# A change to a kernel

A Trainium2 kernel in raw Bass. Each change is traced through the code before it is run; then its result is given, and at the end why.

## The inputs

From the reference program:

~~~python
kernel_name = 'mk_xattn_ffn_d4_seqx_r8_f1ecb8'
~~~

The reference program's inputs, by name, type and shape:

~~~text
x: float32 [16, 64, 512]
ctx_4096: float32 [16, 64, 512]
L0_xattn_Wq: float32 [64, 64]
L0_xattn_bq: float32 [64]
L0_xattn_Wk: float32 [64, 64]
L0_xattn_bk: float32 [64]
L0_xattn_Wv: float32 [64, 64]
L0_xattn_bv: float32 [64]
L0_xattn_Wo: float32 [64, 64]
L0_xattn_bo: float32 [64]
L0_ffn_w_gate: float32 [256, 512]
L0_ffn_s_wgate: float32 [256]
L0_ffn_w_up: float32 [256, 512]
L0_ffn_s_wup: float32 [256]
L0_ffn_w_down: float32 [512, 256]
L0_ffn_s_wdown: float32 [512]
L0_ffn_inv_gate: float32 [512]
L0_ffn_inv_up: float32 [512]
L0_ffn_inv_inter: float32 [256]
L1_xattn_Wq: float32 [512, 4096]
L1_xattn_Wk: float32 [512, 1024]
L1_xattn_Wv: float32 [512, 1024]
L1_xattn_Wo: float32 [4096, 512]
L1_xattn_q_norm_w: float32 [128]
L1_xattn_k_norm_w: float32 [128]
L1_ffn_weight: float32 [512, 512]
L1_ffn_bias: float32 [512]
L2_xattn_Wq: float32 [512, 512]
L2_xattn_Wk: float32 [512, 128]
L2_xattn_Wv: float32 [512, 128]
L2_xattn_Wo: float32 [512, 512]
L2_ffn_A: float32 [64, 16, 512]
L2_ffn_B: float32 [64, 512, 16]
L2_ffn_Wr: float32 [64, 512]
L3_xattn_Wq: float32 [1536, 512]
L3_xattn_Wk: float32 [384, 512]
L3_xattn_Wv: float32 [384, 512]
L3_xattn_Wo: float32 [512, 1536]
L3_ffn_weight_q3: int32 [8192, 32]
L3_ffn_weight_ranges: float16 [8192, 2]
L3_ffn_bias: float16 [512]
~~~

## The kernel

This version passes the check below. Parts that the changes do not touch are left out, as marked.

~~~python
from contextlib import ExitStack
import numpy as np
import concourse.bass as bass
from concourse import mybir
F32 = mybir.dt.float32
F32R = mybir.dt.float32r
BF16 = mybir.dt.bfloat16
F16 = mybir.dt.float16
I32 = mybir.dt.int32
ALU = mybir.AluOpType
ACT = mybir.ActivationFunctionType
AX = mybir.AxisListType.X
ADD, SUB, MUL, MAX, MIN = ALU.add, ALU.subtract, ALU.mult, ALU.max, ALU.min
NT = 8
# ... lines 15 to 18 left out
BIG = 31448
def view(ap, offset, dims):
    return bass.AP(tensor=ap.tensor, offset=ap.offset + offset, ap=[list(ap.ap[0])] + [list(d) for d in dims])
# ... lines 22 to 25 left out
def pipeline(starts, stages, first=()):
    at = {s: i for i, s in enumerate(starts)}
# ... lines 28 to 40 left out
def stage_order():
# ... lines 42 to 83 left out
    f3 = ["f3_stats", "f3_rows", "f3_turn", "f3_mm"]
# ... lines 85 to 92 left out
    for _ in range(3):
        first, second = next(att0), next(att1)
# ... lines 95 to 130 left out
def psum_uses(stage, i):
# ... lines 132 to 175 left out
        return [(0, (3,)), (1, (4,))]
# ... lines 177 to 186 stand in the diff
        return [("p", (6 + i % 2,))]
# ... lines 188 to 194 left out
        self.bank, self.n = bank, n
# ... lines 196 to 204 left out
PSUM = psum_table()
def layer_norms():
    stats, rows = {}, {}
# ... lines 208 to 222 left out
class Gate:
    def __init__(self, e, own):
        self.e, self.own, self.n, self.met = e, own, 0, {}
    def wait_ge(self, sem, value):
        if value > self.met.get(sem.name, 0):
            self.e.wait_ge(sem, value)
            self.met[sem.name] = value
    def mark(self, ins):
        self.n += 1
        ins.then_inc(self.own, 1)
class PoolGate(Gate):
# ... lines 234 to 236 left out
    def to(self, sem):
        self.sent[sem.name] = self.sent.get(sem.name, 0) + 1
        self.last = sem, self.sent[sem.name]
        return sem, 1
class Signals:
    pass
def build_program(nc, d, out):
    ctx = ExitStack()
    with ctx:
        def sb(name, shape, dt=F32):
            return ctx.enter_context(nc.sbuf_tensor(name, shape, dt))
        def sem(name):
            return ctx.enter_context(nc.semaphore(name))
        S = Signals()
        full = [sem(f"bank{b}_full") for b in range(8)]
        free = [sem(f"bank{b}_free") for b in range(8)]
        for use in PSUM.values():
            use.full, use.free = full[use.bank], free[use.bank]
        S.dve, S.act, S.pool = sem("dve_step"), sem("act_step"), sem("pool_step")
        S.mv, S.rstd, S.xn = sem("ln_stats"), sem("ln_rstd"), sem("ln_rows")
        S.zero, S.zp, S.two = sem("dve_constants"), sem("pool_constants"), sem("l0_wo_masked")
        S.cp, S.qx, S.band = sem("l0_windows"), sem("l0_q_masked"), sem("l0_band")
        S.exp0, S.rc0, S.pn0 = sem("l0_exp"), sem("l0_reciprocal"), sem("l0_probs")
        S.mg, S.qs, S.qg, S.qu = sem("f0_smoothed"), sem("f0_step"), sem("f0_q_gate"), sem("f0_q_up")
        S.sg, S.sx, S.it, S.mi, S.qi = (sem("f0_gate"), sem("f0_exp"), sem("f0_inter"), sem("f0_inter_smoothed"),
                                        sem("f0_q_inter"))
        S.x0f, S.cth, S.ctl = sem("f0_x"), sem("ctx_high"), sem("ctx_low")
# ... lines 264 to 270 stand in the diff
        S.kx, S.e2, S.r2, S.p2 = sem("l2_k_masked"), sem("l2_exp"), sem("l2_reciprocal"), sem("l2_probs")
        S.nm, S.g2, S.w3f = sem("f2_max"), sem("f2_exp"), sem("f3_weight")
        D = Signals()
        D.x = [sem(f"d_row{t}") for t in range(NT)]
        D.cn = [sem(f"d_cn{k}") for k in range(2)]
        D.ident, D.nw, D.w0, D.f0, D.ct = sem("d_ident"), sem("d_nw"), sem("d_w0"), sem("d_f0"), sem("d_ct")
        D.wq1, D.wo1, D.kv1, D.w2q, D.mk = sem("d_wq1"), sem("d_wo1"), sem("d_kv1"), sem("d_w2q"), sem("d_masks")
        D.f1, D.x2, D.wb, D.w2o, D.f2, D.x3 = (sem("d_f1"), sem("d_x2"), sem("d_wb"), sem("d_w2o"), sem("d_f2"),
                                               sem("d_x3"))
        D.wo3, D.w3, D.f3, D.out = sem("d_wo3"), sem("d_w3"), sem("d_f3"), sem("d_out")
        banks = [ctx.enter_context(nc.psum_tensor(f"pb{i}", [128, 1024], F32)) for i in range(4)]
        def bank(use):
            return banks[use.bank // 2][:, 512 * (use.bank % 2):512 * (use.bank % 2) + 512]
# ... lines 284 to 296 left out
        CXf = [sb(n, [128, 8192])[:, :] for n in ("CXhf", "CXlf")]
        cT, LT = CXf[1], CXf[0]
        R0 = 0
        R1, RF, RW = R0 + 7224, R0 + 19512, R0 + 28376
        with ExitStack() as places:
            here = [0]
            def at(name, lo, n, dt=F32R):
                if lo > here[0]:
                    places.enter_context(nc.sbuf_tensor(f"before_{name}", [128, lo - here[0]], F32))
                here[0] = lo + n
                return places.enter_context(nc.sbuf_tensor(name, [128, n], dt))[:, :]
            woh, wol = at("woh", R1, 2048), at("wol", R1 + 2048, 2048)
            oh, ol = at("oh", R1 + 4096, 1024), at("ol", R1 + 5120, 1024)
            wqh, wql = at("wqh", R1 + 6144, 2048), at("wql", R1 + 8192, 2048)
            wkh, wkl = at("wkh", R1 + 10240, 1024), at("wkl", R1 + 11264, 1024)
            w2h, w2l = at("w2h", R0 + 27288, 1024), at("w2l", RW + 2048, 1024)
        with ExitStack() as places:
            here = [0]
# ... lines 315 to 322 stand in the diff
            w3fh, w3fl = at("w3fh", R0 + 12384, 2048), at("w3fl", R0 + 14432, 2048)
        big = sb("big", [128, BIG])
        def carve(lo, hi):
            pos = [lo]
# ... lines 327 to 333 left out
        def slots(al, n, size, dt=F32):
# ... lines 335 to 349 left out
        def q2_rows(b, rp):
            lo = (b % 2 * 2 + rp) * 2048 + b // 2 * 256 + 64
# ... lines 352 to 376 left out
        wq1, w1 = al(2048), al(1024)
        wo1 = [big[:, R1 + 2048:R1 + 4096]] + [big[:, RF:RF + 2048]] * 7
# ... lines 379 to 390 left out
        w2q, w2kv = al(2048).rearrange("p (c r n) -> p c r n", c=4, r=4), al(1024)
# ... lines 392 to 408 left out
        al = carve(R0, R0 + 8192)
        K3a, V3 = al(2048), al(6144).rearrange("p (b n) -> p b n", b=16)
        Q3 = carve(R0 + 9784, R0 + 11832)(2048)
# ... lines 412 to 418 stand in the diff
        E3, PT3 = slots(al, 2, 512), slots(al, 2, 512)
        b3h, b3 = al(512, F16), al(512)
        q3 = big[:, R0 + 14432:R0 + 16480].bitcast(I32)
        w3f = q3.bitcast(F32)
# ... lines 423 to 433 stand in the diff
        l2_done = PSUM["l2_c", 7, "p"]
        f2_done = PSUM["f2_o", 7, "p"]
        kv3_done = PSUM["l3_kv", 7, "v15"]
        def project_use(j):
            return PSUM["l1_d", j, "p"] if j < 64 else PSUM["l3_c", j - 64, "p"]
        def cn_place(t):
            return CPt[t % 2], D.cn[t % 2], 16 * (t // 2 + 1)
        def xn_user(kind, t):
            if kind == "l0":
                return PSUM["l0_project", 4 * t, "q"]
# ... lines 444 to 450 stand in the diff
                p = PSUM[kind + "_turn", t, "p"]
                xb = xn[:, XN[kind, t] % 2, :]
                on.wait_ge(S.xn, ROWS[kind, t] + 1)
# ... lines 454 to 629 left out
            def weigh(p, turned, hd, v_of, pt):
                on.wait_ge(turned.free, turned.n + 1)
                on.wait_ge(p.free, p.n)
                for s in range(2):
# ... lines 634 to 647 stand in the diff
                turn_probs(PSUM["l1_t", i, "p"], i, E1[i % 2])
            def l1_v(i):
                on.wait_ge(S.v, i + 1)
                weigh(PSUM["l1_v", i, "p"], PSUM["l1_t", i, "p"], 128, lambda s: v1[i % 4][:, s * 128:s * 128 + 128],
                      PT1[i % 2])
            def l1_d(i):
                n = weight_turn(i)
                if n is not None:
                    on.wait_ge(S.mx4, n + 1)
# ... lines 657 to 663 stand in the diff
            def f1_mm(t):
                p, turned, w = PSUM["f1_mm", t, "p"], PSUM["f1_turn", t, "p"], PSUM["l1_d", 34, "w4"]
# ... lines 666 to 668 left out
                x3 = quarters(xT4[t % 2])
# ... lines 670 to 672 left out
            def l2_kv(k):
                hf, which = divmod(k, 2)
                p = PSUM["l2_kv", k, "p"]
                on.wait_ge(S.w2l, 2)
# ... lines 677 to 783 left out
            def l3_kv(i):
                g = i // 2
                lt_ready("l3", 2 * g)
# ... lines 787 to 799 stand in the diff
                else:
                    on.wait_ge(S.w3kl, 6)
                    for b in range(4 * g, 4 * g + 4):
                        p = PSUM["l3_kv", i, f"v{b}"]
# ... lines 804 to 811 left out
            def l3_q(i):
                h, t = divmod(i, NT)
                if t % 4:
                    return
# ... lines 816 to 840 stand in the diff
                        c0 = (2 * (t % 4) + s) * 256 + k * 128
                        a = pe.matmul(bank(p)[:, (2 * s + k) * 128:(2 * s + k) * 128 + 128], Q3[0:96, c0:c0 + 128],
                                      k3_rows(2 * t + s, h), start=(s + k == 0),
# ... lines 844 to 847 left out
            def l3_v(i):
                h, t = divmod(i, NT)
                for b in (14, 15):
                    v3 = PSUM["l3_kv", 7, f"v{b}"]
                    on.wait_ge(v3.free, v3.n + 1)
# ... lines 853 to 860 stand in the diff
                on.wait_ge(S.f3l, 4)
# ... lines 862 to 869 left out
            do = dict(begin=begin, l0_project=l0_project, l0_scores=l0_scores, l0_turn=l0_turn, l0_weigh=l0_weigh,
# ... lines 871 to 874 left out
                      l3_v=l3_v, l3_c=l3_c, f3_mm=f3_mm)
# ... lines 876 to 880 left out
        def vector_program(v):
# ... lines 882 to 899 left out
            def rows(kind, t):
                n = STATS[kind, t]
                x_ready(kind, t)
                on.wait_ge(S.rstd, n + 1)
                if kind == "f0":
                    dst = xb0
                    on.wait_ge(S.mg, 2 * t)
                else:
                    k = XN[kind, t]
                    dst = xn[:, k % 2, :]
                    if k >= 2 and XN_AT[k - 2][0] == "f1":
                        on.wait_ge(S.mx4, 4 + XN_AT[k - 2][1] + 1)
                    elif k >= 2:
                        user = xn_user(*XN_AT[k - 2])
                        on.wait_ge(user.full, user.n + 1)
                v.tensor_scalar(dst, X[:, t, :], mv[:, n % 4, 0:1], rs[:, n % 4, :], SUB, MUL).then_inc(S.xn, 1)
# ... lines 916 to 924 left out
            def turn(kind, t):
                p, old = PSUM[kind + "_turn", t, "p"], None
                on.wait_ge(S.xh, SPLIT[kind, t] + 1)
                if kind == "l3":
                    old = PSUM["l2_s", 2 * t + 1, 1]
                elif kind == "f3":
                    old = PSUM[lt_user(kind, t)]
# ... lines 932 to 942 stand in the diff
                ex, top = s_[:, 0:16], s_[:, 16:32]
                on.mark(v.tensor_reduce(am, s3, AX, MAX, apply_absolute_value=True))
# ... lines 945 to 967 left out
                v.scalar_tensor_tensor(q4[n % 2].rearrange("p (g n) -> p g n", g=16), bc(top, 32), -1.0, r3_,
                                       MUL, MAX).then_inc(S.mx4, 1)
# ... lines 970 to 1021 left out
            def f0_gate(t):
# ... lines 1023 to 1029 left out
                v.scalar_tensor_tensor(g0, bank(p)[:, 0:256], s_[:, 1:2], sgw, MUL, MUL).then_inc(S.sg, 1)
                v.scalar_tensor_tensor(u0, bank(p)[:, 256:512], s_[:, 4:5], suw, MUL, MUL).then_inc(p.free, 1)
# ... lines 1032 to 1049 left out
            def f0_down(t):
                p, s_ = PSUM["f0_down", t, "p"], s0[t % 6]
                on.wait_ge(p.full, p.n + 1)
                v.scalar_tensor_tensor(xg0, bank(p), s_[:, 7:8], sdw, MUL, MUL).then_inc(p.free, 1)
# ... lines 1054 to 1070 stand in the diff
                on.wait_ge(S.rr, i + 1)
                if i >= 2:
                    turned = PSUM["l1_b", i - 2, "q"]
                    on.wait_ge(turned.full, turned.n + 1)
                v.tensor_tensor(quarters(qn[i % 2]), quarters(bank(p)),
                                bc(rr[i % 2][:, 0:4], 128), MUL).then_inc(p.free, 1)
# ... lines 1077 to 1079 left out
                    on.wait_ge(turned.full, turned.n + 1)
                v.tensor_tensor(kn[i % 2].rearrange("p (g n) -> p g n", g=2),
# ... lines 1082 to 1088 stand in the diff
                p, k = PSUM["l1_b", i, "q"], PSUM["l1_b", i, "k"]
                if i >= 2:
# ... lines 1091 to 1097 left out
                v.tensor_scalar(KT[i % 2], bank(k)[:, 0:256], wk_, None, MUL).then_inc(k.free, 1)
# ... lines 1099 to 1102 left out
                v.tensor_reduce(m[j % 2], quarters(bank(p)), AX, MAX, negate=True).then_inc(S.m, 1)
            def row_reciprocal(p, j, z, r):
# ... lines 1105 to 1128 stand in the diff
            def f1_norm(t):
                rows("f1", t)
# ... lines 1131 to 1136 left out
            def l2_a(b):
# ... lines 1138 to 1144 left out
                v.tensor_tensor(VX[b % 5], bank(p)[:, 0:128], M2, MUL).then_inc(p.free, 1)
# ... lines 1146 to 1203 left out
            def f2_h(t):
# ... lines 1205 to 1208 left out
                for n in range(2):
                    p = PSUM["f2_h", t, n]
                    on.wait_ge(p.full, p.n + 1)
                    v.tensor_tensor(hg[:, n * 512:n * 512 + 512].rearrange("p (g k) -> p g k", g=32),
                                    bank(p).rearrange("p (g k) -> p g k", g=32),
                                    bc(g5[t % 2][:, 32 * n:32 * n + 32], 16), MUL).then_inc(p.free, 1)
# ... lines 1215 to 1248 stand in the diff
                    c = slice(512 * j, 512 * j + 512)
                    v.tensor_tensor(w3fl[:, c], w3f[:, c], w3fh[:, c].bitcast(F32), SUB).then_inc(S.f3l, 1)
# ... lines 1251 to 1272 left out
        def scalar_program(a):
            on = Gate(a, S.act)
            def turn(kind, t):
# ... lines 1276 to 1279 left out
                if (kind, t) in SPLIT:
# ... lines 1281 to 1291 stand in the diff
                    a.dma_start(dst, d[name]).then_inc(D.w0, 16)
# ... lines 1293 to 1296 left out
                a.copy(bandb[0:16], band[0:16]).then_inc(S.band, 1)
            def l0_project(u):
# ... lines 1299 to 1306 left out
                a.copy(VW[u % 4], bank(p)).then_inc(p.free, 1)
            def q_and_k(u, t):
# ... lines 1309 to 1312 left out
                a.activation(qs[t % 2], bank(p), ACT.Identity, bias=bq0, scale=1.0).then_inc(p.free, 1)
# ... lines 1314 to 1346 left out
            def to_steps(x, rr_, n, done):
                on.wait_ge(S.qs, n)
                on.wait_ge(S.zero, 7)
                a.activation(x, x, ACT.Identity, bias=mgp, scale=rr_).then_inc(done, 1)
# ... lines 1351 to 1356 left out
            def ints(p, dst, n):
                on.wait_ge(p.full, p.n + 1)
                on.wait_ge(S.zero, 6)
                a.activation(dst, bank(p)[:, 0:n], ACT.Identity, bias=mg, scale=1.0).then_inc(p.free, 1)
# ... lines 1361 to 1366 left out
            def f0_gate(t):
                on.wait_ge(S.sg, t + 1)
                on.wait_ge(S.it, t)
                a.activation(e0, g0, ACT.Exp, scale=-1.0).then_inc(S.sx, 1)
# ... lines 1371 to 1374 left out
                ints(PSUM["f0_turn2", t, "p"], qiT, 256)
# ... lines 1376 to 1383 stand in the diff
                    if first + j or i >= 2:
# ... lines 1385 to 1390 left out
            def l1_q(i):
                h, t = divmod(i, NT)
                on.wait_ge(S.rr, i - 1)
                if i == 0:
                    read = PSUM["l0_scores", 4 * NT - 1, "S"]
# ... lines 1396 to 1402 stand in the diff
                squares(i, k, 4, 256).then_inc(S.ss, 1)
                if i >= 4:
                    o = PSUM["l1_v", i - 4, "p"]
                    on.wait_ge(o.full, o.n + 1)
# ... lines 1407 to 1417 stand in the diff
                p, k, s = PSUM["l1_b", i, "q"], PSUM["l1_b", i, "k"], PSUM["l1_s", i - 2, "p"]
# ... lines 1419 to 1423 left out
                a.activation(KT[i % 2], bank(k)[:, 0:256], ACT.Copy, scale=wk_).then_inc(k.free, 1)
# ... lines 1425 to 1435 left out
            def turn_probs(p, pt, weighed):
                on.wait_ge(p.full, p.n + 1)
# ... lines 1438 to 1451 stand in the diff
                turn_probs(PSUM["l1_t", i, "p"], PT1[i % 2], PSUM["l1_v", i - 2, "p"] if i >= 2 else None)
# ... lines 1453 to 1459 stand in the diff
            def l1_d(i):
                h, t = divmod(i, NT)
                n = weight_turn(i)
                if n is not None:
                    copy_bf16(PSUM["l1_d", i, "w4"], w4T[:, :, n * 128:n * 128 + 128])
# ... lines 1465 to 1471 stand in the diff
                    on.wait_ge(w.full, w.n + 1)
                copy_bf16(PSUM["f1_turn", t, "p"], quarters(xT4[t % 2]))
            def l2_kv(k):
                hf, which = divmod(k, 2)
                p, read = PSUM["l2_kv", k, "p"], PSUM["l1_k", 8 * NT - 1, "p"]
                on.wait_ge(read.full, read.n + 1)
# ... lines 1478 to 1486 left out
            def l2_q(n):
                for r in range(4):
# ... lines 1489 to 1491 left out
                    rows = q2_rows(4 * n, r // 2)
                    a.copy(view(rows, r % 2 * 64, [[256, 2], [4096, 2], [1, 64]]),
                           bank(p)[:, 0:256].rearrange("p (t b q) -> p t b q", t=2, b=2)).then_inc(p.free, 1)
            def l2_s(b):
                for rp in range(2):
                    p, s_ = PSUM["l2_s", b, rp], sm[(2 * b + rp) % 6]
                    on.wait_ge(p.free, p.n + 1)
                    a.activation(s_, s_, ACT.Exp, scale=0.25).then_inc(S.e2, 1)
# ... lines 1500 to 1508 left out
            def f2_a(t):
# ... lines 1510 to 1513 left out
                a.activation(g5[t % 2], s5[t % 2], ACT.Exp, bias=nm[t % 2][:, 0:1], scale=1.0).then_inc(S.g2, 1)
            def f2_b(t):
# ... lines 1516 to 1518 left out
                for n in range(2):
                    p = PSUM["f2_b", t, n]
                    on.wait_ge(p.full, p.n + 1)
# ... lines 1522 to 1531 stand in the diff
                on.wait_ge(l2_done.full, l2_done.n + 1)
# ... lines 1533 to 1539 stand in the diff
                        y = a.copy(k3_rows(0, h, 4), bank(p)[0:96, :])
                    else:
# ... lines 1542 to 1550 stand in the diff
                    return
                on.wait_ge(f2_done.full, f2_done.n + 1)
# ... lines 1553 to 1579 stand in the diff
                    on.wait_ge(kv3_done.full, kv3_done.n + 1)
                    a.copy(w3fh[:, 512 * j:512 * j + 512], w3f[:, 512 * j:512 * j + 512]).then_inc(S.f3h, 1)
            do = dict(begin=begin, l0_project=l0_project, l0_scores=l0_scores, l0_turn=l0_turn, l0_weigh=l0_weigh,
# ... lines 1583 to 1585 left out
                      l3_a=l3_a, l3_t=l3_t, l3_v=l3_v, l3_c=l3_c)
# ... lines 1587 to 1591 left out
        def pool_program(g):
# ... lines 1593 to 1718 left out
            def l3_c(i):
# ... lines 1720 to 1753 left out
        def sync_program(s):
            on = Gate(s, None)
            def load(dst, src, landed):
                s.dma_start(dst, src).then_inc(landed, 16)
# ... lines 1758 to 1807 left out
            def l1_d(i):
# ... lines 1809 to 1811 left out
                on.wait_ge(S.wol, 4 * (h + 2))
# ... lines 1813 to 1817 left out
            def f1_begin(_):
# ... lines 1819 to 1821 left out
                on.wait_ge(S.wol, 4)
# ... lines 1823 to 1826 left out
            def f2_begin(_):
# ... lines 1828 to 1834 left out
                load(w3kv, d["w3kv"], D.x3)
            def l3_begin(_):
                on.wait_ge(l2_done.full, l2_done.n + 1)
# ... lines 1838 to 1844 stand in the diff
                load(q3, d["q3"], D.f3)
                for c in range(4):
                    for k in range(2):
# ... lines 1848 to 1855 stand in the diff
                    on.wait_ge(S.w3l, 3 * (h + 2))
                    load(w3[h + 2], d["w3"][h + 2][:, 0:1536], D.w3)
# ... lines 1858 to 1865 stand in the diff
                    on.wait_ge(x.free, x.n + 1)
# ... lines 1867 to 1882 left out
def host_layout(i):
# ... lines 1884 to 1911 left out
    def rep(a, dt=np.float32):
        return np.tile(np.asarray(a)[None, :], (128, 1))
    def rows(w, k):
        return c(w.reshape(k, 128, -1).transpose(1, 0, 2))
# ... lines 1916 to 1921 left out
    w1 = np.zeros((8, 128, 5120), np.float32)
# ... lines 1923 to 1936 left out
    g = np.arange(128) // 16
    m["M2"] = (g[None, :] % 2 == (p // 64)[:, None]).astype(np.float32)
    m["km"] = (g[:, None] % 4 == np.arange(4)[None, :]).astype(np.float32)
# ... lines 1940 to 1950 stand in the diff
    for k, n in (("mn", 0), ("mx", 1)):
        m[k] = rows(np.repeat(rg[:, :, n].T, 32, axis=0), 4).reshape(128, 4, 2, 2, 128).transpose(0, 1, 3, 2, 4)
# ... lines 1953 to 1968 left out
~~~

## The check

Each version is built for the chip and then run in the instruction-level simulator with its race detector on. The run must end, and the outputs must be finite and agree with the reference within bounds. A version can fail by a data race, a semaphore race, a deadlock, NaN or inf, wrong values, a read of memory that it has not written, or a refusal by the build. The simulator fills memory that was never written with NaN and refuses most reads of bytes that still belong to an earlier tile. The race detector takes semaphore waits and drains, with what follows from them, as order. Queue order serves between TensorE's matmuls and transposes, except in the row-tile case below; on another engine it does not order a compute instruction's write after an earlier compute instruction's read, whatever the distance. It also counts as data races, when nothing orders them, two engines on one PSUM bank and 32-partition quadrant, reads included; two matmuls from different row tiles of one tiling mode into one bank and quadrant; and two Pool instructions in which different Q7 cores both read or both write the same 16 partitions, the cores being counted from each operand's start partition. A wait on an engine's compute instruction covers its earlier compute instructions. Most reads of SBUF or PSUM bytes last written under another tensor's name are refused, padding included.

## Change 1, to the kernel above

~~~diff
--- before.py
+++ after.py
@@ -177,10 +177,10 @@
     if stage in ("f2_h", "f2_b"):
         return [(0, sh), (1, sh)]
     if stage == "l3_kv":
-        return ([(f"k{h}", (1 + h % 2,)) for h in range(4)] if i % 2 == 0
+        return ([(f"k{c}", (1, 2)) for c in range(3)] if i % 2 == 0
                 else [(f"v{b}", (3 + b % 2,)) for b in range(2 * i - 2, 2 * i + 2)])
     if stage == "l3_q":
-        return [(k, (k % 2,)) for k in range(4)] if i % 4 == 0 else []
+        return [(c, (0, 1)) for c in range(3)] if i % 4 == 0 else []
     if stage in ("l3_a", "l3_t", "l3_v"):
         return [("p", ({"l3_a": 2, "l3_t": 4, "l3_v": 5}[stage],))]
     if stage == "l3_c":
@@ -264,7 +264,8 @@
         S.xh, S.ss, S.v, S.rr = sem("x_high"), sem("l1_squares"), sem("l1_v"), sem("l1_rms")
         S.wkh, S.wkl, S.w2h, S.w2l = sem("w1_high"), sem("w1_low"), sem("w2kv_high"), sem("w2kv_low")
         S.w3h, S.w3l, S.w3kh, S.w3kl = sem("w3_high"), sem("w3_low"), sem("w3kv_high"), sem("w3kv_low")
-        S.f3h, S.f3l = sem("f3_high"), sem("f3_low")
+        S.f3h, S.f3l, S.k3, S.q3 = sem("f3_high"), sem("f3_low"), sem("l3_k_heads"), sem("l3_q_heads")
+        S.wo3h, S.wo3l, S.oh3 = sem("wo3_high"), sem("wo3_low"), sem("l3_out_high")
         S.wqh, S.wql, S.woh, S.wol = sem("wq_high"), sem("wq_low"), sem("wo_high"), sem("wo_low")
         S.m, S.r, S.pn, S.oh = sem("att_max"), sem("att_reciprocal"), sem("att_probs"), sem("att_out_high")
         S.mx4, S.xb = sem("mxfp4"), sem("x_bias")
@@ -315,8 +316,8 @@
             w3h = at("w3h", R0 + 8192, 1536)
             w3kh = at("w3kh", R0 + 12384, 3072)
             w3l = at("w3l", R0 + 16992, 1536)
-            woh3, wol3 = at("woh3", R0 + 20064, 2048), at("wol3", R0 + 22112, 2048)
-            oh3, ol3 = at("oh3", R0 + 24160, 1024), at("ol3", R0 + 25184, 1024)
+            woh3, wol3 = at("woh3", R0 + 20064, 1536), at("wol3", R0 + 22112, 1536)
+            oh3, ol3 = at("oh3", R0 + 24160, 768), at("ol3", R0 + 25184, 768)
             w3kl = at("w3kl", RW, 3072)
         with ExitStack() as places:
             here = [0]
@@ -412,7 +413,7 @@
         rg = carve(R0 + 11832, R0 + 12384)(512)
         w3kv = big[:, RW:RW + 3072]
         w3 = [big[:, R0 + 16992:R0 + 18528]] + [big[:, R0 + 18528:R0 + 20064]] * 3
-        wo3 = [big[:, R0 + 22112:R0 + 24160]] + [big[:, R0 + 26208:R0 + 28256]] * 3
+        wo3 = [big[:, R0 + 22112:R0 + 23648]] + [big[:, R0 + 26208:R0 + 27744]] * 3
         al = carve(R0 + 28256, RW)
         m3, z3, r3 = slots(al, 2, 4), slots(al, 2, 4), slots(al, 2, 4)
         al = carve(RW, BIG)
@@ -423,11 +424,13 @@
         mn, mx = [x.bitcast(F16) for x in CXf]
         def range_rows(part, c):
             return view(part, c * 4096 + 6 * 512, [[512, 2], [384, 2], [1, 128]])
-        def k3_rows(b, h, n=1):
+        def third(c):
+            return slice(32 * c, 32 * c + 32)
+        def k3_rows(b, h, n=1, r=slice(0, 96)):
             g, k = divmod(b, 4)
             if g == 0:
-                return K3a[0:96, h * 512 + k * 128:h * 512 + k * 128 + 128 * n]
-            return view(CXf[k // 2][0:96], h * 2048 + (2 * g - 2 + k % 2) * 256,
+                return K3a[r, h * 512 + k * 128:h * 512 + k * 128 + 128 * n]
+            return view(CXf[k // 2][r], h * 2048 + (2 * g - 2 + k % 2) * 256,
                         ([[256, n]] if n > 1 else []) + [[192, 2], [1, 64]])
         l0_done = PSUM["l0_out", 4 * NT - 1, "o"]
         l1_done = PSUM["l1_d", 8 * NT - 1, "p"]
@@ -444,7 +447,7 @@
             return PSUM[{"l1": "l1_turn", "l2": "l2_turn", "f2": "f2_turn", "l3": "l3_turn", "f3": "f3_turn"}[kind], t, "p"]
         def lt_user(kind, t):
             return {"l1": None, "l2": ("l1_k", 56 + t, "p"), "f2": ("l2_q", t // 2, 3), "l3": ("f2_h", t, 1),
-                    "f3": ("l3_q", 24 + t // 4 * 4, 3)}[kind]
+                    "f3": ("l3_q", 24 + t // 4 * 4, 2)}[kind]
         def tensor_program(pe):
             on = Gate(pe, None)
             def turn(kind, t):
@@ -634,14 +637,15 @@
                     a = pe.matmul(bank(p)[0:hd, s * 256:s * 256 + 256], v_of(s), pt[:, s * 256:s * 256 + 256],
                                   start=(s == 0), stop=True, skip_group_check=True)
                 a.then_inc(p.full, 1)
-            def project(p, o, hd, k, parts):
+            def project(p, o, size, k, parts):
                 on.wait_ge(o.free, o.n + 1)
                 on.wait_ge(p.free, p.n)
                 n = 0
-                for h in range(4):
+                for c in range(size):
                     for x, y in three(*parts):
-                        a = pe.matmul(bank(p), x[0:hd, 512 * k + h * 128:512 * k + h * 128 + 128],
-                                      y[0:hd, 512 * h:512 * h + 512], start=(n == 0), stop=(n == 11))
+                        lo = (size * k + c) * 128
+                        a = pe.matmul(bank(p), x[:, lo:lo + 128], y[:, 512 * c:512 * c + 512], start=(n == 0),
+                                      stop=(n == 3 * size - 1))
                         n += 1
                 a.then_inc(p.full, 1)
             def l1_t(i):
@@ -657,7 +661,7 @@
                     on.wait_ge(S.zero, 1)
                     turn_b(PSUM["l1_d", i, "w4"], q4[n % 2])
                 on.wait_ge(S.wol, 4 * (i // NT) + 4)
-                project(PSUM["l1_d", i, "p"], PSUM["l1_v", i, "p"], 128, i % 2, (oh, ol, woh, wol))
+                project(PSUM["l1_d", i, "p"], PSUM["l1_v", i, "p"], 4, i % 2, (oh, ol, woh, wol))
             def f1_turn(t):
                 on.wait_ge(S.mx4, 4 + t + 1)
                 turn_b(PSUM["f1_turn", t, "p"], q4[t % 2])
@@ -787,13 +791,13 @@
                 lt_ready("l3", 2 * g + 1)
                 if i % 2 == 0:
                     on.wait_ge(S.w3kl, 3)
-                    for h in range(4):
-                        p = PSUM["l3_kv", i, f"k{h}"]
+                    for k in range(3):
+                        p = PSUM["l3_kv", i, f"k{k}"]
                         on.wait_ge(p.free, p.n)
                         n = 0
                         for c in range(4):
                             for x, y in three(CXh, CXl, w3kh, w3kl):
-                                a = pe.matmul(bank(p)[0:96, :], y[:, c * 384 + h * 96:c * 384 + h * 96 + 96],
+                                a = pe.matmul(bank(p), y[:, c * 384 + k * 128:c * 384 + k * 128 + 128],
                                               kv_rows(x, c, 4 * g, 4), start=(n == 0), stop=(n == 11))
                                 n += 1
                         a.then_inc(p.full, 1)
@@ -816,25 +820,23 @@
                 on.wait_ge(S.w3l, 3 * h + 3)
                 for tt in range(t, t + 4):
                     lt_ready("l3", tt)
-                for k in range(4):
+                for k in range(3):
                     p = PSUM["l3_q", i, k]
                     on.wait_ge(p.free, p.n)
                     n = 0
                     for c in range(4):
                         for x, y in three(CXh, CXl, w3h, w3l):
-                            a = pe.matmul(bank(p)[0:96, :], y[:, c * 384 + k * 96:c * 384 + k * 96 + 96],
+                            a = pe.matmul(bank(p), y[:, c * 384 + k * 128:c * 384 + k * 128 + 128],
                                           x_tiles(x, c, t, 4), start=(n == 0), stop=(n == 11))
                             n += 1
                     a.then_inc(p.full, 1)
             def l3_a(i):
                 h, t = divmod(i, NT)
-                p, q, k3 = PSUM["l3_a", i, "p"], PSUM["l3_q", i // 4 * 4, 3], PSUM["l3_kv", 6, "k3"]
-                on.wait_ge(q.free, q.n + 1)
-                q = PSUM["l3_q", i // 4 * 4, 2]
-                on.wait_ge(q.free, q.n + 1)
-                on.wait_ge(k3.free, k3.n + 1)
-                k3 = PSUM["l3_kv", 6, "k2"]
-                on.wait_ge(k3.free, k3.n + 1)
+                p = PSUM["l3_a", i, "p"]
+                for c in (1, 2):
+                    q, k3 = PSUM["l3_q", i // 4 * 4, c], PSUM["l3_kv", 6, f"k{c}"]
+                    on.wait_ge(q.free, q.n + 1)
+                    on.wait_ge(k3.free, k3.n + 1)
                 on.wait_ge(p.free, p.n)
                 for s in range(2):
                     for k in range(2):
@@ -853,8 +855,8 @@
                 weigh(PSUM["l3_v", i, "p"], PSUM["l3_t", i, "p"], 96, lambda s: V3[:, 2 * t + s, h * 96:h * 96 + 96],
                       PT3[i % 2])
             def l3_c(i):
-                on.wait_ge(S.wol, 32 + 4 * (i // NT) + 4)
-                project(PSUM["l3_c", i, "p"], PSUM["l3_v", i, "p"], 96, i % 2, (oh3, ol3, woh3, wol3))
+                on.wait_ge(S.wo3l, 3 * (i // NT) + 3)
+                project(PSUM["l3_c", i, "p"], PSUM["l3_v", i, "p"], 3, i % 2, (oh3, ol3, woh3, wol3))
             def f3_mm(t):
                 p = PSUM["f3_mm", t, "p"]
                 lt_ready("f3", t)
@@ -932,11 +934,11 @@
                 if old is not None:
                     on.wait_ge(old.full, old.n + 1)
                 v.tensor_tensor(x_tile(CXl, t), quarters(bank(p)), x_tile(CXh, t).bitcast(F32), SUB).then_inc(p.free, 1)
-            def low_parts(lo, hi, raw, hd, n, high, low, s, first=0):
-                for j in range(first, n):
+            def low_parts(lo, hi, raw, n, high, low, s):
+                for j in range(n):
                     c = slice(512 * j, 512 * j + 512)
                     on.wait_ge(high, n * s + j + 1)
-                    v.tensor_tensor(lo[0:hd, c], raw[0:hd, c], hi[0:hd, c].bitcast(F32), SUB).then_inc(low, 1)
+                    v.tensor_tensor(lo[:, c], raw[:, c], hi[:, c].bitcast(F32), SUB).then_inc(low, 1)
             def mxfp4(src, n):
                 am, s_ = am4[n % 2], s4[n % 2]
                 s3 = src.rearrange("p (g n) -> p g n", g=16)
@@ -1054,17 +1056,17 @@
             def l1_begin(_):
                 on.wait_ge(D.nw, 32)
                 on.mark(v.scalar_tensor_tensor(wk_, qw, 128 ** -0.5, kw, MUL, MUL))
-                low_parts(wql, wqh, wq1, 128, 4, S.wqh, S.wql, 0)
-                low_parts(wkl, wkh, w1, 128, 2, S.wkh, S.wkl, 0)
+                low_parts(wql, wqh, wq1, 4, S.wqh, S.wql, 0)
+                low_parts(wkl, wkh, w1, 2, S.wkh, S.wkl, 0)
                 marks.wk = on.n
             def l1_k(i):
                 h, t = divmod(i, NT)
                 if t == NT - 1 and h < 7:
-                    low_parts(wql, wqh, wq1, 128, 4, S.wqh, S.wql, h + 1)
+                    low_parts(wql, wqh, wq1, 4, S.wqh, S.wql, h + 1)
                 if i == 3:
-                    low_parts(wol, woh, wo1[0], 128, 4, S.woh, S.wol, 0)
+                    low_parts(wol, woh, wo1[0], 4, S.woh, S.wol, 0)
                 if i == 60:
-                    low_parts(w2l, w2h, w2kv, 128, 2, S.w2h, S.w2l, 0)
+                    low_parts(w2l, w2h, w2kv, 2, S.w2h, S.w2l, 0)
             def l1_n(i):
                 h, t = divmod(i, NT)
                 p, k = PSUM["l1_q", i, "p"], PSUM["l1_k", i, "p"]
@@ -1082,7 +1084,7 @@
                                 bank(k).rearrange("p (g n) -> p g n", g=2)[:, :, 0:128],
                                 bc(rr[i % 2][:, 4:6], 128), MUL).then_inc(k.free, 1)
                 if t == NT - 1 and h < 7:
-                    low_parts(wkl, wkh, w1, 128, 2, S.wkh, S.wkl, h + 1)
+                    low_parts(wkl, wkh, w1, 2, S.wkh, S.wkl, h + 1)
             def l1_b(i):
                 if i >= 7 * NT:
                     return
@@ -1105,24 +1107,22 @@
                 on.wait_ge(p.free, p.n + 1)
                 on.wait_ge(S.pn, j - 1)
                 v.reciprocal(r[j % 2], z[j % 2]).then_inc(S.r, 1)
-            def out_low(p, j, hd, high, low):
-                k = 512 * (j % 2)
-                hi, lo = [x[0:hd, k:k + 512].rearrange("p (h b q) -> p b h q", h=4, b=2) for x in (high, low)]
-                on.wait_ge(S.oh, j + 1)
-                v.tensor_tensor(lo, bank(p)[0:hd].rearrange("p (b h q) -> p b h q", b=2, h=4), hi.bitcast(F32),
-                                SUB).then_inc(p.free, 1)
             def l1_s(i):
                 row_max(PSUM["l1_s", i, "p"], i, PSUM["l1_s", i - 2, "p"] if i >= 2 else None, m1)
             def l1_z(i):
                 row_reciprocal(PSUM["l1_s", i, "p"], i, z1, r1)
             def l1_v(i):
-                out_low(PSUM["l1_v", i, "p"], i, 128, oh, ol)
+                p, k = PSUM["l1_v", i, "p"], 512 * (i % 2)
+                hi, lo = [x[:, k:k + 512].rearrange("p (h b q) -> p b h q", h=4, b=2) for x in (oh, ol)]
+                on.wait_ge(S.oh, i + 1)
+                v.tensor_tensor(lo, bank(p).rearrange("p (b h q) -> p b h q", b=2, h=4), hi.bitcast(F32),
+                                SUB).then_inc(p.free, 1)
             def l1_d(i):
                 h, t = divmod(i, NT)
                 n = weight_quant(i)
                 add_x(t, PSUM["l1_d", i, "p"])
                 if t == NT - 1 and h < 7:
-                    low_parts(wol, woh, wo1[h + 1], 128, 4, S.woh, S.wol, h + 1)
+                    low_parts(wol, woh, wo1[h + 1], 4, S.woh, S.wol, h + 1)
                 if n is not None:
                     on.wait_ge(D.f1, 32)
                     mxfp4(wr4[:, n, :], n)
@@ -1215,34 +1215,74 @@
             def f2_o(t):
                 add_x(t, PSUM["f2_o", t, "p"])
             def l3_begin(_):
-                low_parts(w3kl, w3kh, w3kv, 128, 6, S.w3kh, S.w3kl, 0)
+                low_parts(w3kl, w3kh, w3kv, 6, S.w3kh, S.w3kl, 0)
             def l3_kv(i):
                 if i == 4:
-                    low_parts(w3l, w3h, w3[0], 128, 3, S.w3h, S.w3l, 0)
+                    low_parts(w3l, w3h, w3[0], 3, S.w3h, S.w3l, 0)
+                on.wait_ge(l2_done.full, l2_done.n + 1)
                 if i % 2 == 0:
+                    g = i // 2
+                    if g:
+                        read = PSUM["l3_kv", i - 1, f"v{4 * g - 1}"]
+                        on.wait_ge(read.full, read.n + 1)
+                    for c in range(3):
+                        p = PSUM["l3_kv", i, f"k{c}"]
+                        on.wait_ge(S.k3, 3 * g + c + 1)
+                        on.wait_ge(p.full, p.n + 1)
+                        if g == 0:
+                            y = v.tensor_copy(k3_rows(0, 3, 4, third(c)), bank(p)[96:128, :])
+                        else:
+                            for s in range(2):
+                                y = v.tensor_copy(k3_rows(4 * g + 2 * s, 3, 2, third(c)),
+                                                  bank(p)[96:128, 256 * s:256 * s + 256]
+                                                  .rearrange("p (t w n) -> p t w n", t=2, w=2))
+                        y.then_inc(p.free, 1)
                     return
-                on.wait_ge(l2_done.full, l2_done.n + 1)
                 for b in range(2 * i - 2, 2 * i + 2):
                     p = PSUM["l3_kv", i, f"v{b}"]
                     on.wait_ge(p.full, p.n + 1)
                     v.tensor_copy(V3[:, b, :], bank(p)[:, 0:384]).then_inc(p.free, 1)
             def l3_main(_):
-                low_parts(wol3, woh3, wo3[0], 96, 4, S.woh, S.wol, 8)
+                low_parts(wol3, woh3, wo3[0], 3, S.wo3h, S.wo3l, 0)
             def l3_q(i):
                 h, t = divmod(i, NT)
+                if t % 4:
+                    return
+                if i == 0:
+                    on.wait_ge(f2_done.full, f2_done.n + 1)
+                else:
+                    s = PSUM["l3_a", i - 1, "p"]
+                    on.wait_ge(s.full, s.n + 1)
+                for c in range(3):
+                    p = PSUM["l3_q", i, c]
+                    on.wait_ge(S.q3, 3 * (i // 4) + c + 1)
+                    on.wait_ge(p.full, p.n + 1)
+                    v.tensor_scalar(Q3[third(c)].rearrange("p (b h q) -> p b h q", h=4, q=64)[:, :, 3, :],
+                                    bank(p)[96:128, :].rearrange("p (b q) -> p b q", b=8), 96 ** -0.5, None,
+                                    MUL).then_inc(p.free, 1)
                 if t == 4 and h < 3:
-                    low_parts(w3l, w3h, w3[h + 1], 128, 3, S.w3h, S.w3l, h + 1)
+                    low_parts(w3l, w3h, w3[h + 1], 3, S.w3h, S.w3l, h + 1)
             def l3_a(i):
                 row_max(PSUM["l3_a", i, "p"], 64 + i, PSUM["l3_a", i - 2, "p"] if i >= 2 else None, m3)
             def l3_z(i):
                 row_reciprocal(PSUM["l3_a", i, "p"], 64 + i, z3, r3)
             def l3_v(i):
-                out_low(PSUM["l3_v", i, "p"], 64 + i, 96, oh3, ol3)
+                p, k = PSUM["l3_v", i, "p"], 384 * (i % 2)
+                hi, lo = [x[:, k:k + 384].rearrange("p (h b q) -> p h b q", h=3, b=2) for x in (oh3, ol3)]
+                o = bank(p).rearrange("p (b h q) -> p h b q", b=2, h=4)
+                on.wait_ge(S.oh3, i + 1)
+                for c in range(3):
+                    on.mark(v.tensor_copy(hi[96:128, c], o[third(c), 3]))
+                v.tensor_tensor(lo[0:96], o[0:96, 0:3], hi[0:96].bitcast(F32), SUB)
+                on.wait_ge(S.dve, on.n)
+                for c in range(3):
+                    y = v.tensor_tensor(lo[96:128, c], o[third(c), 3], hi[96:128, c].bitcast(F32), SUB)
+                y.then_inc(p.free, 1)
             def l3_c(i):
                 h, t = divmod(i, NT)
                 add_x(t, PSUM["l3_c", i, "p"])
                 if t == NT - 1 and h < 3:
-                    low_parts(wol3, woh3, wo3[h + 1], 96, 4, S.woh, S.wol, 9 + h)
+                    low_parts(wol3, woh3, wo3[h + 1], 3, S.wo3h, S.wo3l, h + 1)
                 if 8 <= i < 16 and i % 2 == 0:
                     j = (i - 8) // 2
                     on.wait_ge(S.f3h, j + 1)
@@ -1281,11 +1321,11 @@
                     a.copy(x_tile(CXh, t), quarters(bank(p))).then_inc(S.xh, 1)
                 else:
                     a.copy(x_tile(LT, t), quarters(bank(p))).then_inc(p.free, 1)
-            def high_parts(hi, raw, hd, n, loaded, n_loaded, high):
+            def high_parts(hi, raw, n, loaded, n_loaded, high):
                 on.wait_ge(loaded, n_loaded)
                 for j in range(n):
                     c = slice(512 * j, 512 * j + 512)
-                    a.copy(hi[0:hd, c], raw[0:hd, c]).then_inc(high, 1)
+                    a.copy(hi[:, c], raw[:, c]).then_inc(high, 1)
             def begin(_):
                 for dst, name in ((wq0, "wq0"), (wk0, "wk0"), (wv0, "wv0"), (wob, "wo0"), (bq0, "bq0"), (bk0, "bk0"),
                                   (bo0, "bo0"), (bv0, "bv0"), (hm, "hm"), (hmo, "hmo"), (pad, "pad"), (band[0:16], "band")):
@@ -1376,8 +1416,8 @@
             def l1_begin(_):
                 read = PSUM["l0_scores", 4 * NT - 1, "S"]
                 on.wait_ge(read.full, read.n + 1)
-                high_parts(wqh, wq1, 128, 4, D.wq1, 16, S.wqh)
-                high_parts(wkh, w1, 128, 2, D.kv1, 16, S.wkh)
+                high_parts(wqh, wq1, 4, D.wq1, 16, S.wqh)
+                high_parts(wkh, w1, 2, D.kv1, 16, S.wkh)
             def squares(i, p, first, width):
                 on.wait_ge(p.full, p.n + 1)
                 for j in range(4 if first == 0 else 2):
@@ -1396,7 +1436,7 @@
                     on.wait_ge(read.full, read.n + 1)
                 squares(i, PSUM["l1_q", i, "p"], 0, 128)
                 if t == NT - 1 and h < 7:
-                    high_parts(wqh, wq1, 128, 4, D.wq1, 16 * (h + 2), S.wqh)
+                    high_parts(wqh, wq1, 4, D.wq1, 16 * (h + 2), S.wqh)
             def l1_k(i):
                 h, t = divmod(i, NT)
                 k = PSUM["l1_k", i, "p"]
@@ -1407,11 +1447,11 @@
                 a.copy(v1[i % 4].rearrange("p (s n) -> p s n", s=2),
                        bank(k).rearrange("p (s n) -> p s n", s=2)[:, :, 128:256]).then_inc(S.v, 1)
                 if t == NT - 1 and h < 7:
-                    high_parts(wkh, w1, 128, 2, D.kv1, 16 * (h + 2), S.wkh)
+                    high_parts(wkh, w1, 2, D.kv1, 16 * (h + 2), S.wkh)
                 if i == 3:
-                    high_parts(woh, wo1[0], 128, 4, D.wo1, 16, S.woh)
+                    high_parts(woh, wo1[0], 4, D.wo1, 16, S.woh)
                 if i == 60:
-                    high_parts(w2h, w2kv, 128, 2, D.x2, 16, S.w2h)
+                    high_parts(w2h, w2kv, 2, D.x2, 16, S.w2h)
             def l1_b(i):
                 if i < 7 * NT:
                     return
@@ -1438,14 +1478,6 @@
                 if weighed is not None:
                     on.wait_ge(weighed.full, weighed.n + 1)
                 a.copy(pt, bank(p)).then_inc(p.free, 1)
-            def out_high(p, j, hd, high):
-                k = 512 * (j % 2)
-                if j >= 2:
-                    w = project_use(j - 2)
-                    on.wait_ge(w.full, w.n + 1)
-                on.wait_ge(p.full, p.n + 1)
-                a.copy(high[0:hd, k:k + 512].rearrange("p (h b q) -> p b h q", h=4, b=2),
-                       bank(p)[0:hd].rearrange("p (b h q) -> p b h q", b=2, h=4)).then_inc(S.oh, 1)
             def l1_s(i):
                 exps(PSUM["l1_s", i, "p"], i, m1, E1[i % 2], z1, PSUM["l1_t", i - 2, "p"] if i >= 2 else None)
             def l1_t(i):
@@ -1453,7 +1485,13 @@
             def l1_v(i):
                 if i == 0:
                     on.wait_ge(l0_done.full, l0_done.n + 1)
-                out_high(PSUM["l1_v", i, "p"], i, 128, oh)
+                p, k = PSUM["l1_v", i, "p"], 512 * (i % 2)
+                if i >= 2:
+                    w = PSUM["l1_d", i - 2, "p"]
+                    on.wait_ge(w.full, w.n + 1)
+                on.wait_ge(p.full, p.n + 1)
+                a.copy(oh[:, k:k + 512].rearrange("p (h b q) -> p b h q", h=4, b=2),
+                       bank(p).rearrange("p (b h q) -> p b h q", b=2, h=4)).then_inc(S.oh, 1)
             def copy_bf16(p, dst):
                 on.wait_ge(p.full, p.n + 1)
                 a.copy(dst, quarters(bank(p).bitcast(BF16)[:, 0:512])).then_inc(p.free, 1)
@@ -1465,7 +1503,7 @@
                 if t == NT - 1 and h < 7:
                     w = PSUM["l1_d", i, "p"]
                     on.wait_ge(w.full, w.n + 1)
-                    high_parts(woh, wo1[h + 1], 128, 4, D.wo1, 16 * (h + 2), S.woh)
+                    high_parts(woh, wo1[h + 1], 4, D.wo1, 16 * (h + 2), S.woh)
             def f1_turn(t):
                 if t >= 2:
                     w = PSUM["f1_mm", t - 2, "p"]
@@ -1522,10 +1560,10 @@
                     a.copy(hT[:, n * 512:n * 512 + 512], bank(p)).then_inc(p.free, 1)
             def l3_begin(_):
                 on.wait_ge(l2_done.full, l2_done.n + 1)
-                high_parts(w3kh, w3kv, 128, 6, D.x3, 16, S.w3kh)
+                high_parts(w3kh, w3kv, 6, D.x3, 16, S.w3kh)
             def l3_kv(i):
                 if i == 4:
-                    high_parts(w3h, w3[0], 128, 3, D.w3, 16, S.w3h)
+                    high_parts(w3h, w3[0], 3, D.w3, 16, S.w3h)
                 if i % 2:
                     return
                 g = i // 2
@@ -1533,7 +1571,7 @@
                 if g:
                     read = PSUM["l3_kv", i - 1, f"v{4 * g - 1}"]
                     on.wait_ge(read.full, read.n + 1)
-                for h in range(4):
+                for h in range(3):
                     p = PSUM["l3_kv", i, f"k{h}"]
                     on.wait_ge(p.full, p.n + 1)
                     if g == 0:
@@ -1542,9 +1580,9 @@
                         for s in range(2):
                             y = a.copy(k3_rows(4 * g + 2 * s, h, 2), bank(p)[0:96, 256 * s:256 * s + 256]
                                        .rearrange("p (t w n) -> p t w n", t=2, w=2))
-                    y.then_inc(p.free, 1)
+                    y.then_inc(S.k3, 1)
             def l3_main(_):
-                high_parts(woh3, wo3[0], 96, 4, D.wo3, 16, S.woh)
+                high_parts(woh3, wo3[0], 3, D.wo3, 16, S.wo3h)
             def l3_q(i):
                 h, t = divmod(i, NT)
                 if t % 4:
@@ -1553,27 +1591,33 @@
                 if i:
                     s = PSUM["l3_a", i - 1, "p"]
                     on.wait_ge(s.full, s.n + 1)
-                for k in range(4):
+                for k in range(3):
                     p = PSUM["l3_q", i, k]
                     on.wait_ge(p.full, p.n + 1)
                     a.activation(Q3[0:96].rearrange("p (b h q) -> p b h q", h=4, q=64)[:, :, k, :],
                                  bank(p)[0:96, :].rearrange("p (b q) -> p b q", b=8), ACT.Copy,
-                                 scale=96 ** -0.5).then_inc(p.free, 1)
+                                 scale=96 ** -0.5).then_inc(S.q3, 1)
                 if t == 4 and h < 3:
-                    high_parts(w3h, w3[h + 1], 128, 3, D.w3, 16 * (h + 2), S.w3h)
+                    high_parts(w3h, w3[h + 1], 3, D.w3, 16 * (h + 2), S.w3h)
             def l3_a(i):
                 on.wait_ge(kv3_done.full, kv3_done.n + 1)
                 exps(PSUM["l3_a", i, "p"], 64 + i, m3, E3[i % 2], z3, PSUM["l3_t", i - 2, "p"] if i >= 2 else None)
             def l3_t(i):
                 turn_probs(PSUM["l3_t", i, "p"], PT3[i % 2], PSUM["l3_v", i - 2, "p"] if i >= 2 else None)
             def l3_v(i):
-                out_high(PSUM["l3_v", i, "p"], 64 + i, 96, oh3)
+                p, k = PSUM["l3_v", i, "p"], 384 * (i % 2)
+                if i >= 2:
+                    w = PSUM["l3_c", i - 2, "p"]
+                    on.wait_ge(w.full, w.n + 1)
+                on.wait_ge(p.full, p.n + 1)
+                a.copy(oh3[0:96, k:k + 384].rearrange("p (h b q) -> p h b q", h=3, b=2),
+                       bank(p)[0:96].rearrange("p (b h q) -> p h b q", b=2, h=4)[:, 0:3]).then_inc(S.oh3, 1)
             def l3_c(i):
                 h, t = divmod(i, NT)
                 if t == NT - 1 and h < 3:
                     w = PSUM["l3_c", i, "p"]
                     on.wait_ge(w.full, w.n + 1)
-                    high_parts(woh3, wo3[h + 1], 96, 4, D.wo3, 16 * (h + 2), S.woh)
+                    high_parts(woh3, wo3[h + 1], 3, D.wo3, 16 * (h + 2), S.wo3h)
                 if 8 <= i < 16 and i % 2 == 0:
                     j = (i - 8) // 2
                     on.wait_ge(S.w3f, j + 1)
@@ -1838,7 +1882,7 @@
                 load(w3[0], d["w3"][0][:, 0:1536], D.w3)
             def l3_main(_):
                 on.wait_ge(f2_done.full, f2_done.n + 1)
-                load(wo3[0], d["w3"][0][:, 1536:3584], D.wo3)
+                load(wo3[0], d["w3"][0][:, 1536:3072], D.wo3)
                 on.wait_ge(S.w3l, 3)
                 load(w3[1], d["w3"][1][:, 0:1536], D.w3)
                 on.wait_ge(kv3_done.full, kv3_done.n + 1)
@@ -1848,8 +1892,8 @@
                         load(range_rows(mn, c)[:, :, k, :], d["mn"][:, c, k], D.f3)
                         load(range_rows(mx, c)[:, :, k, :], d["mx"][:, c, k], D.f3)
                 load(b3h, d["b3"], D.f3)
-                on.wait_ge(S.wol, 36)
-                load(wo3[1], d["w3"][1][:, 1536:3584], D.wo3)
+                on.wait_ge(S.wo3l, 3)
+                load(wo3[1], d["w3"][1][:, 1536:3072], D.wo3)
             def l3_q(i):
                 h, t = divmod(i, NT)
                 if t == 4 and h < 2:
@@ -1858,8 +1902,8 @@
             def l3_c(i):
                 h, t = divmod(i, NT)
                 if t == NT - 1 and h < 2:
-                    on.wait_ge(S.wol, 32 + 4 * (h + 2))
-                    load(wo3[h + 2], d["w3"][h + 2][:, 1536:3584], D.wo3)
+                    on.wait_ge(S.wo3l, 3 * (h + 2))
+                    load(wo3[h + 2], d["w3"][h + 2][:, 1536:3072], D.wo3)
             def end(_):
                 for t in range(NT):
                     x = PSUM["f3_mm", t, "p"]
@@ -1940,11 +1984,13 @@
     m["wr"] = rows(i["L2_ffn_Wr"].T, 4)
     m["wa"] = rows(i["L2_ffn_A"].reshape(1024, 512).T, 4)
     m["wb"] = rows(i["L2_ffn_B"].transpose(0, 2, 1).reshape(1024, 512), 8)
-    m["w3kv"] = np.concatenate([rows(i[f"L3_xattn_W{n}"].T, 4).reshape(128, 1536) for n in "kv"], 1)
-    w3 = np.zeros((4, 128, 3584), np.float32)
+    packed = np.concatenate([np.r_[96 * k:96 * k + 96, 288 + 32 * k:320 + 32 * k] for k in range(3)])
+    m["w3kv"] = np.concatenate([rows(i["L3_xattn_Wk"][packed].T, 4).reshape(128, 1536),
+                                rows(i["L3_xattn_Wv"].T, 4).reshape(128, 1536)], 1)
+    w3 = np.zeros((4, 128, 3072), np.float32)
     for h in range(4):
-        w3[h, :, :1536] = rows(i["L3_xattn_Wq"][h * 384:h * 384 + 384].T, 4).reshape(128, 1536)
-        w3[h, :96, 1536:] = i["L3_xattn_Wo"][:, h * 384:h * 384 + 384].T.reshape(4, 96, 512).transpose(1, 0, 2).reshape(96, 2048)
+        w3[h, :, :1536] = rows(i["L3_xattn_Wq"][h * 384 + packed].T, 4).reshape(128, 1536)
+        w3[h, :, 1536:] = rows(i["L3_xattn_Wo"][:, h * 384 + packed].T, 3).reshape(128, 1536)
     m["w3"] = w3
     m["q3"] = rows(i["L3_ffn_weight_q3"].reshape(512, 512).T, 4).reshape(128, 2048)
     rg = i["L3_ffn_weight_ranges"].reshape(512, 16, 2)
~~~

### Trace

1. Hunks in order.
   - `psum_uses`: `l3_kv` goes from k0..k3 to k0..k2 on banks (1, 2). `l3_q` goes from 4 uses to 3 on banks (0, 1).
   - Semaphores: adds `S.k3`, `S.q3`, `S.wo3h`, `S.wo3l`, `S.oh3`.
   - `at(...)`: `woh3`/`wol3` become 1536 wide and `oh3`/`ol3` 768 wide. `wo3` raw slots become 1536 wide.
   - `third(c)` and a partition argument for `k3_rows`; `lt_user` now names l3_q index 2.
   - Tensor engine: `project(size)`; `l3_kv` and `l3_q` with 128 columns; `l3_a` waits; `l3_c` on `S.wo3l`.
   - Vector: `low_parts` loses `hd`; `out_low` is inlined; new bodies for `l3_kv`, `l3_q`, `l3_v`.
   - Scalar: `high_parts` loses `hd`; `out_high` is inlined; `S.k3`, `S.q3`, `S.oh3` increments.
   - Sync: `wo3` loads of 1536 columns on `S.wo3l`. Host: `packed` order for Wk, Wq, Wo.

2. Packing. For k=0, `packed` gives rows 0..95 then 288..319; k=1 gives 96..191 then 320..351; k=2 gives 192..287 then 352..383. Chunk k thus carries head k on partitions 0..95 and head 3's rows 32k..32k+31 on 96..127. `rows(Wk[packed].T, 4)` gives 4 x 384 = 1536 columns, and the matmul takes `y[:, c * 384 + k * 128:...+128]`, which ends at 1536 for c=3, k=2. `Wo[:, h*384 + packed].T` is (384, 512), so `rows(.., 3)` gives 1536. The mathematics holds.

3. PSUM counts. K: `stop=(n == 11)` with 4 x 3 products is right. `project`: size 4 gives stop at 11, size 3 gives stop at 8. Addresses: `lo = (size * k + c) * 128` reaches (3+2)*128 = 640, ending at 768, the width of `oh3`. For l1 it equals the old `512 * k + 128 * c`. `y[:, 512*c:512*c+512]` ends at 1536. The chooser behind two-bank tuples is left out; nothing is claimed about it beyond the `free`/`full` counts being carried by each use.

4. K evacuation. Does Vector meet Scalar on one bank and quadrant? Scalar reads `bank(p)[0:96]` and increments `S.k3`. Vector waits `S.k3 >= 3g + c + 1`: g=0, c=0 wants 1; g=2, c=1 wants 8; g=3, c=2 wants 12, and Scalar gives exactly 3 per group, 12 in all. Vector then reads `[96:128]` and increments `p.free`. Both the order and the quadrants differ, so it closes.

5. K destinations. For g=0 the Vector copy goes to `K3a[third(c), 1536:2048]`, 512 columns from 512. For g=1 it goes to `view(CXf[...][third(c)], 6144 + ...)`, with pattern [256,2],[192,2],[1,64] against `(t w n)` = 2 x 2 x 64. Those bytes belong to the previous group's context; the wait on `v{4g-1}` of l3_kv i-1 is repeated on Vector, and `l2_done` precedes it. Starts 0, 32, 64 with 32 partitions are quadrant starts. It closes.

6. Q evacuation. Vector waits `S.q3 >= 3*(i//4) + c + 1`: i=0 gives 1..3; i=12 gives 10..12; i=28 gives 22..24. Scalar acts at i = 0, 4, .., 28, three times each: 24. The write `Q3[third(c)]...[:, :, 3, :]` is (32, 8, 64) and the source `(b q)` with b=8 is (32, 8, 64). Old Q3 readers are covered by `l3_a, i - 1`. In `l3_a`, waits on the `free` of c = 1 and 2 cover c = 0, because Vector's earlier instructions are covered. It closes.

7. Weights. `S.wo3h` gains 3 per round, and Vector waits `n*s + j + 1`: s=0 gives 1..3, s=3 gives 10..12. Tensor waits `3*(i//8)+3`: 3 to 12. Sync waits 3 before `wo3[1]`, then 6 and 9 for h=0 and 1. The old `S.wol` offsets of 32 leave with their users; l1's own use, 4 to 32, remains. It closes.

8. Attention output on Scalar. Destination: `oh3[0:96, k:k+384].rearrange("p (h b q) -> p h b q", h=3, b=2)` is (96, 3, 2, 64). Source: `"p (b h q) -> p h b q"` with b=2, h=4 is (96, 4, 2, 64), and `[:, 0:3]` gives (96, 3, 2, 64). The shapes agree.

9. Attention output on Vector. `hi, lo` use `"p (h b q) -> p h b q"`, so each is (128, 3, 2, 64). The source is `o = bank(p).rearrange("p (b h q) -> p b h q", b=2, h=4)`, with b before h: (128, 2, 4, 64). Is it indexed as b-first?
   - `v.tensor_copy(hi[96:128, c], o[third(c), 3])`: the second axis of `o` is b, of size 2, and the index is 3. The destination is (32, 2, 64). The index is outside the axis; even if it were let through, the remaining dimensions are (4, 64) = 256 elements against 128.
   - `v.tensor_tensor(lo[0:96], o[0:96, 0:3], hi[0:96]...)`: 0:3 runs on the axis of size 2. Cut or not, the result is (96, 2 or 3, 4, 64) = 512 or 768 elements per partition against 384.
   - The l1 body uses the same o order, but with `hi, lo` as `p b h q`; there the axes agree. Only l3 changed its own views to `p h b q`.
   This is met on the first trip, i=0, while the program is being assembled, before any simulation. No wait or value repairs it.

10. Remaining places. The same body orders `hi[96:128]` before its own read by `on.mark` and `on.wait_ge(S.dve, on.n)`. Reuse of `hi` at i-2 is covered by Scalar's wait on `l3_c, i - 2` before `S.oh3`. The mixed operands have one PSUM and one SBUF input each, so the Trainium skill's VectorE rule on two SBUF inputs in different quadrants does not bite.

11. Weighing. Packing, counters and reuse all close. The one fault is `o` in Vector's `l3_v`, indexed as if heads came first. It is certain on every schedule and comes at construction, as an out-of-range index or a shape mismatch, so the forecast is a refusal by the build.

Verdict before the run: the build refuses it (chance of passing: 6 in 100).

### Result

The version passed the check. It also gave the right result on a Trainium2 chip.

## Why change 1 passed

A near version failed with a data race:

~~~text
PsumBankConflict: PSUM bank conflict (core 0): DVE READ(pb2) and the earlier Activation READ(pb2) both use PSUM bank 5, partitions 0-31, and nothing orders them: the earlier instruction is Activation instruction #1399 and engine DVE is only synchronized with Activation instructions through #1398.
Prior Instruction I-16250 : ACT TensorCopy wait:S[bank5_full]>=134 out=[dt.float32r@oh3_set:[[768, 96], [1, 384]]] in=[dt.float32@pb2_set+512:[[1024, 96], [64, 3], [256, 2], [1, 64]]]  update:S[l3_out_high]++1
[cut]
~~~

From that version to this one:

~~~diff
--- before.py
+++ after.py
@@ -1271,11 +1271,7 @@
                 hi, lo = [x[:, k:k + 384].rearrange("p (h b q) -> p h b q", h=3, b=2) for x in (oh3, ol3)]
                 o = bank(p).rearrange("p (b h q) -> p h b q", b=2, h=4)
-                on.wait_ge(p.full, p.n + 1)
-                if i >= 2:
-                    w = PSUM["l3_c", i - 2, "p"]
-                    on.wait_ge(w.full, w.n + 1)
+                on.wait_ge(S.oh3, i + 1)
                 for c in range(3):
                     on.mark(v.tensor_copy(hi[96:128, c], o[third(c), 3]))
-                on.wait_ge(S.oh3, i + 1)
                 v.tensor_tensor(lo[0:96], o[0:96, 0:3], hi[0:96].bitcast(F32), SUB)
                 on.wait_ge(S.dve, on.n)
~~~

The riskiest place is Vector's new `l3_v`. `v.tensor_copy(hi[96:128, c], o[third(c), 3])` reads PSUM partitions 0-95 of the bank that Scalar reads with `bank(p)[0:96]` for `oh3[0:96]`. If Vector waited only on `p.full`, both engines could read the bank at once. `on.wait_ge(S.oh3, i + 1)` now stands before the three copies. Scalar's copy carries `.then_inc(S.oh3, 1)`, so that read has finished before Vector touches the bank.

The near version waited only on `p.full` and on `l3_c, i - 2`, and put the `S.oh3` wait after the copies. Its message gives a DVE read against an Activation read of bank 5, partitions 0-31. The Activation instruction waits `bank5_full`, writes `oh3` and updates `l3_out_high`. DVE was synchronized only through #1398, one short of #1399. Partitions 0-31 fit `third(0)`, so the DVE side is likely the c = 0 copy.

The deciding rule is in the message and in the Trainium skill's PSUM page: two engines on one bank and quadrant collide, reads against reads included. On a chip the near version risks `PSUM_COLLISION` and wrong reads (not run).

The two removed waits are not lost. Scalar takes both before its copy, so `S.oh3` carries them to Vector.

The trace in hindsight. The forecast was wrong. Step 9 failed by misreading the layout of `o` as batch-first, and built the refusal on that. The view is heads-first, `"p (b h q) -> p h b q"`, the same order as Scalar's source in step 8. So `o[third(c), 3]` is (32, 2, 64), matching `hi[96:128, c]`, and `o[0:96, 0:3]` is (96, 3, 2, 64), matching `lo[0:96]`. Step 9 is also wrong that the l1 body uses the same order as `o`: l1 views its bank as `p b h q`, and l3 changed the bank view together with `hi` and `lo`. A look back at the line against its three uses and against Scalar's twin would have shown this.

Step 10 ordered the `hi` bytes and covered their reuse correctly, but never asked whether Vector's and Scalar's reads of the shared bank could overlap. Step 4 asked just that for the K bank; for `l3_v` the answer was the first wait, `on.wait_ge(S.oh3, i + 1)`.

To carry over. When a change splits the evacuation of one PSUM bank between Scalar and Vector, check that the second engine waits for the first one's completed read before its own first access, wherever they share a quadrant, even if both only read.
